# A change to a kernel

A Trainium2 kernel in raw Bass. Each change is traced through the code before it is run; then its result is given, and at the end why.

## The inputs

From the reference program:

~~~python
kernel_name = 'mk_adaln_ffn_d1_seqx_r8_d5fad7'
~~~

The reference program's inputs, by name, type and shape:

~~~text
x: float32 [16, 128, 128]
cond_64: float32 [16, 64]
mask_BxS_bf1: bool [16, 128]
L0_cond_g_norm: float32 [128]
L0_cond_Wq: float32 [128, 1024]
L0_cond_Wkv: float32 [128, 128]
L0_cond_q_scale: float32 [64]
L0_cond_k_scale: float32 [64]
L0_cond_null_attn_bias: float32 [16]
L0_cond_w0: float32 [1, 128]
L0_cond_b0: float32 [128]
L0_cond_g0: float32 [128]
L0_cond_w1: float32 [128, 128]
L0_cond_b1: float32 [128]
L0_cond_g1: float32 [128]
L0_cond_w2: float32 [128, 16]
L0_cond_b2: float32 [16]
L0_cond_Wout: float32 [1024, 128]
L0_cond_g_out: float32 [128]
L0_ffn_sg: float32 [352, 128]
L0_ffn_su: float32 [352, 128]
L0_ffn_sd: float32 [128, 352]
L0_ffn_rg: float32 [7, 352, 128]
L0_ffn_ru: float32 [7, 352, 128]
L0_ffn_rd: float32 [7, 128, 352]
L0_ffn_wr: float32 [7, 128]
L0_ffn_rb: float32 [7]
~~~

## The kernel

This version passes the check below. Parts that the changes do not touch are left out, as marked.

~~~python
from contextlib import ExitStack
import concourse.bass as bass
from concourse import mybir
ALU = mybir.AluOpType
ACT = mybir.ActivationFunctionType
AX_X = mybir.AxisListType.X
F32 = mybir.dt.float32
F32R = mybir.dt.float32r
I32 = mybir.dt.int32
U32 = mybir.dt.uint32
P = 128
NEG = -1e30
EPS = 1e-5
NORM_GUARD_SQ = 1e-24
RSQRT_MAGIC = 0x5F3759DF
def need(eng, sem, value):
    if not isinstance(value, int) or value > 0:
        eng.wait_ge(sem, value)
def adaln_ffn_kernel(nc: bass.Bass, x, cond, mask, g_norm, wq, wkv, q_scale, k_scale, null_bias, w0, b0, g0,
                     w1, b1, g1, w2, b2, wout, g_out, shared_gate, shared_up, shared_down, routed_gate, routed_up, routed_down, router_w, router_bias, out):
    NB, S, D = x.shape
    H = null_bias.shape[0]
    DH = cond.shape[1]
    HD = H * DH
    NE, I, _ = routed_gate.shape
    assert S == P and D == P and 2 * DH == P
    SCALE = 8.0
    KEYS = S + 1
    HC = 4
    NCH = H // HC
    QT = HD // P
    HALF = QT // 2
# ... lines 33 to 40 stand in the diff
    PAIR = 2 * P
    E = NE + 1
    EARLY, LATE = range(4), range(4, NE + 1)
    TOP = 2
    ROUTED = (TOP * NB * S + NE * (P - 1)) // P
# ... lines 46 to 51 stand in the diff
    with ctx:
        def sb(name, shape, dt=F32):
            return ctx.enter_context(nc.sbuf_tensor(name, shape, dt))
        def sem(name):
            return ctx.enter_context(nc.semaphore(name))
        def shared(tile, at, *shape, parts=P):
            n = 1
            for k in shape:
                n *= k
            dims = " ".join(f"d{k}" for k in range(len(shape)))
# ... lines 62 to 68 stand in the diff
        xn = sb("xn", [P, NB, D])
        xnT = sb("xnT", [P, NB * S])
# ... lines 71 to 75 left out
        stat = sb("stat", [P, 8, 32])
# ... lines 77 to 82 left out
        bias = sb("bias", [P, H, KEYS])
        biasm_space = sb("biasm_space", [P, 2 * H * KEYS])
        BIASM_FREE = 2 * ICH * IC + 2 * ICH * P
        biasm = shared(biasm_space, 0, 2, H, KEYS)
        kdup = shared(biasm_space, 0, NB + 1, 2, DH)
        madd = sb("madd", [P, NB, KEYS])
# ... lines 89 to 98 left out
        q_space = sb("q_space", [P, 2 * QT * P])
# ... lines 100 to 110 left out
        p_space = sb("p_space", [P, 2 * H * KEYS])
# ... lines 112 to 120 left out
        o_space = sb("o_space", [P, 2 * HD])
        oT_space = sb("oT_space", [P, 2 * QT * P])
        oT = shared(oT_space, 0, 2, QT * P)
        GRAW, DRAW = 2 * ICH * D, ICH * IC
# ... lines 125 to 132 stand in the diff
        DT = sb("DT", [IC, E, ICH, D])
        YT = xnT
# ... lines 135 to 139 left out
        router_sb = sb("router_sb", [NE, D])
        router_wT = sb("router_wT", [P, NE + 1])
        rbr = sb("rbr", [P, NE])
        iota7 = sb("iota7", [P, NE])
        iota_tile = sb("iota_tile", [P, ROUTED])
# ... lines 145 to 151 stand in the diff
        chosen = shared(o_space, 2 * NB * NE, TOP, NB, NE)
        load = shared(o_space, 4 * NB * NE, NB, NE)
# ... lines 154 to 172 stand in the diff
        dest_ring = sb("dest_ring", [P, RING], U32)
        result = shared(oT_space, 0, RING, D)
        result_in = (xn, xnT[:, :].rearrange("p (b d) -> p b d", b=NB))
        gor = sb("gor", [P, D])
        dma_x = [sem(f"dma_x{g}") for g in range(NB // 4)]
        dma_wq, dma_scales, dma_mask, dma_mlp0, dma_mlp, dma_rows, dma_null, dma_wo = (sem(n) for n in (
# ... lines 179 to 181 left out
        const_made, pool_step, dve_step = (sem(n) for n in ("const_made", "pool_step", "dve_step"))
        mask_made, null_made, null_turned, null_kept = (sem(n) for n in ("mask_made", "null_made", "null_turned", "null_kept"))
        expert_turned, expert_kept, expert_split, expert_low, expert_down = (sem(n) for n in (
# ... lines 185 to 187 left out
        biasm_made, scored, biased, maxed, exped, inv_made, p_normed = (sem(n) for n in (
            "biasm_made", "scored", "biased", "maxed", "exped", "inv_made", "p_normed"))
        p_turned, p_kept, pn_turned, pn_kept, mixed, oT_kept, y_made, y_kept = (sem(n) for n in (
            "p_turned", "p_kept", "pn_turned", "pn_kept", "mixed", "oT_kept", "y_made", "y_kept"))
        yh_made, yl_made, gate_made, up_made, silu_made, h_made, h_turned, hT_kept, down_made, down_kept, fin_made = (
            sem(n) for n in ("yh_made", "yl_made", "gate_made", "up_made", "silu_made", "h_made", "h_turned",
# ... lines 194 to 211 stand in the diff
            return ap.unsqueeze(2).to_broadcast([ap.shape[0], ap.shape[1], n])
        def row(v, n=P):
            return bass.AP(v.tensor, v.offset, [[0, n], [1, v.shape[-1]]])
# ... lines 215 to 220 stand in the diff
            def single(u):
                step(u, u % RING, u // RING, lambda k: None if not 0 <= u - k < TILES else
# ... lines 223 to 255 left out
        def _(sp):
# ... lines 257 to 271 left out
            sp.wait_ge(hrev_made, 1)
            sp.wait_ge(const_made, CONSTS)
            sp.dma_start(bias_dram, hrevT[:, :]).then_inc(bias_stored, 16)
            sp.wait_ge(bias_stored, 16)
            sp.dma_start(bias[:, :, 0:S], bass.AP(bias_dram.tensor, 0, [[1, P], [2 * P, H], [1, S]])).then_inc(bias_loaded, 16)
# ... lines 277 to 296 stand in the diff
                sp.dma_start(out[4 * g:4 * g + 4, :, :].rearrange("b s d -> s b d"),
                             xs[:, 4 * g:4 * g + 4, :]).then_inc(out_stored, 16)
            sp.wait_ge(out_stored, 16 * (NB // 4))
        @block.gpsimd
        def _(pool):
            done = 0
            def own(ins):
                nonlocal done
                done += 1
                ins.then_inc(pool_step, 1)
                pool.wait_ge(pool_step, done)
            own(nc.gpsimd.memset(ident[:, :], 0.0))
            nc.gpsimd.affine_select(out=ident[:, :], in_=ident[:, :], compare_op=ALU.not_equal, fill=1.0, base=0,
                                    pattern=[[-1, P]], channel_multiplier=1).then_inc(const_made, 1)
            own(nc.gpsimd.memset(hsel[:, :, :], 1.0))
            own(nc.gpsimd.affine_select(out=hsel[:, :, :], in_=hsel[:, :, :], compare_op=ALU.is_ge, fill=0.0, base=0,
                                        pattern=[[2 * DH, QT // GROUPS], [-DH, P // GROUPS]], channel_multiplier=1))
            nc.gpsimd.affine_select(out=hsel[:, :, :], in_=hsel[:, :, :], compare_op=ALU.is_ge, fill=0.0, base=DH - 1,
                                    pattern=[[-2 * DH, QT // GROUPS], [DH, P // GROUPS]], channel_multiplier=-1).then_inc(const_made, 1)
# ... lines 316 to 321 stand in the diff
                nc.gpsimd.memset(d[:, I:ICH * IC], 0.0).then_inc(const_made, 1)
            nc.gpsimd.memset(KB[:, :, :, :], 0.0).then_inc(const_made, 1)
            nc.gpsimd.memset(hrevT[:, P:2 * P], NEG).then_inc(const_made, 1)
            nc.gpsimd.memset(fill_row[:, 0:DEST_AT], 0.0).then_inc(const_made, 1)
            nc.gpsimd.memset(madd[:, :, S:KEYS], 0.0).then_inc(const_made, 1)
            nc.gpsimd.memset(ints[:, 0, :], 1).then_inc(const_made, 1)
            nc.gpsimd.memset(ints[:, 1, :], RSQRT_MAGIC).then_inc(const_made, 1)
            nc.gpsimd.memset(fill_row[:, DEST_AT:ROW].bitcast(I32), NOWHERE).then_inc(const_made, 1)
            nc.gpsimd.iota(iota_tile[:, :], pattern=[[1, ROUTED]], base=0, channel_multiplier=0,
                           allow_small_or_imprecise_dtypes=True).then_inc(const_made, 1)
# ... lines 332 to 360 left out
            def step(t, p, on):
# ... lines 362 to 368 left out
                def norm_p(c, back):
                    if on(back):
# ... lines 371 to 374 left out
                        nc.gpsimd.tensor_tensor(v, v, spread(inv[:, b % 2, heads], KEYS), ALU.mult).then_inc(p_normed, 1)
# ... lines 376 to 379 left out
                add_mask(3, 2)
# ... lines 381 to 406 stand in the diff
                    out=result_dram[:, :], out_offset=bass.IndirectOffsetOnAxis(ap=dest_ring[:, m:m + 1], axis=0),
                    in_=result[:, m, :], in_offset=None, bounds_check=TOP * NB * S - 1,
# ... lines 409 to 411 left out
        ma, va, ta, ra = (stat[:, k, 0:NB] for k in range(4))
# ... lines 413 to 427 left out
        def _(act):
# ... lines 429 to 479 left out
            for g in range(1, NB // 4, 2):
                act.wait_ge(k_turned, g + 1)
                for k in range(2):
                    rows = slice(k * DH, (k + 1) * DH)
                    last = nc.scalar.activation(KB[rows, 4 * g:4 * g + 4, k, 0:S],
                                                bank[g % 4][rows, :].rearrange("p (b n) -> p b n", b=4), ACT.Copy,
                                                scale=kq[rows, 2:3])
                last.then_inc(kT_odd_kept, 1)
# ... lines 488 to 497 stand in the diff
                    if on(0):
                        half = slice(c * HALF * P, (c + 1) * HALF * P)
                        act.wait_ge(q_made, 2 * t + c + 1)
                        need(act, scored, NCH * (t - 2) + 2 * c + 2)
                        nc.scalar.activation(qT[:, p, half].rearrange("p (k s) -> p k s", k=HALF),
                                             bank[4][:, :].rearrange("p (k s) -> p k s", k=HALF)[:, :, ::-1], ACT.Copy).then_inc(q_kept, 1)
# ... lines 504 to 534 left out
                def keep_sums():
                    if on(0):
                        act.wait_ge(sumsq_made, t + 1)
                        nc.scalar.activation(sums_sb[:, :], bank[7][:, 0:P], ACT.Copy).then_inc(sums_kept, 1)
                def keep_oT(g, back):
                    if on(back):
                        b = t - back
                        act.wait_ge(mixed, NCH * b + 2 * (g + 1))
# ... lines 543 to 555 stand in the diff
                prepare(0)
# ... lines 557 to 561 left out
                keep_pT(3)
# ... lines 563 to 578 stand in the diff
                    act.wait_ge(h_turned, n + 1)
                    need(act, down_made, n - 1)
                    nc.scalar.activation(hT[:, (m - 3) % 2, :], bank[4 + (m - 3) % 2][0:IC, 0:ICH * P],
                                         ACT.Copy).then_inc(hT_kept, 1)
# ... lines 583 to 598 left out
        def _(dve):
            done = 0
            def own(ins):
                nonlocal done
                done += 1
                ins.then_inc(dve_step, 1)
                dve.wait_ge(dve_step, done)
# ... lines 606 to 695 left out
            last.then_inc(kT_kept, 1)
            dve.wait_ge(dma_rows, 16 * ROW_DMAS)
            nc.vector.tensor_copy(bias[:, :, S], nullb[:, :]).then_inc(nullb_made, 1)
            def low_expert(e):
                for k in range(2):
# ... lines 701 to 725 stand in the diff
                    if on(1):
                        n = NCH * (t - 1) + c
# ... lines 728 to 747 left out
                def invert(c, back):
                    if on(back):
                        b = t - back
                        dve.wait_ge(exped, NCH * b + c + 1)
                        heads = slice(c * HC, (c + 1) * HC)
                        nc.vector.reciprocal(inv[:, b % 2, heads], den[:, b % 2, heads]).then_inc(inv_made, 1)
                def prepare(k):
                    if t < 2:
                        low_expert(LATE[2 * t + k])
# ... lines 757 to 763 stand in the diff
                        def link(ins):
# ... lines 765 to 770 left out
                        link(nc.vector.tensor_scalar(norm_in[:, 0, 0:H].rearrange("p (i j r) -> p i j r", j=GROUPS, r=2),
# ... lines 772 to 783 stand in the diff
                invert(1, 1)
                scores(3)
# ... lines 786 to 833 stand in the diff
                own(nc.vector.tensor_tensor(tiles_up[:, 1 - side, EPAD:EPAD + NE], tiles_up[:, side, EPAD:EPAD + NE],
# ... lines 835 to 857 stand in the diff
                    if kind(0) == "routed":
                        r = u - NB
                        dve.wait_ge(rows_loaded[m], 16 * (lap - NB // RING + 1))
# ... lines 861 to 900 left out
        def _(pe):
            def turn(out, in_):
                n = in_.shape[0]
                return nc.tensor.transpose(out, in_, ident[0:n, 0:n])
            def mm(out, a, b, start, stop):
                return nc.tensor.matmul(out, a, b, start=start, stop=stop, skip_group_check=True)
# ... lines 907 to 960 left out
            for b in range(NB + 1):
# ... lines 962 to 966 left out
                if b % 4 == 3 or b == NB:
                    last.then_inc(k_turned, 1)
# ... lines 969 to 971 left out
            pe.wait_ge(dma_wo, 16)
# ... lines 973 to 978 stand in the diff
                    if on(back):
                        b = t - back
                        n = NCH * b + c
                        pe.wait_ge(q_kept, 2 * b + 1 + c // 2)
                        if n == 0:
                            pe.wait_ge(kT_kept, NB // 8 + 1)
# ... lines 985 to 1060 left out
                def turn_sums():
                    if on(0):
                        pe.wait_ge(sums_kept, t + 1)
                        turn(bank[7][:, P:2 * P], sums_sb[:, :]).then_inc(sums_turned, 1)
# ... lines 1065 to 1067 left out
                scores(0, 1)
                scores(1, 1)
# ... lines 1070 to 1075 stand in the diff
                scores(2, 1)
                mix(1, 2)
                sum_squares()
                turn_p(3)
                scores(3, 1)
# ... lines 1081 to 1110 stand in the diff
                if kind(0) == "routed":
                    r = u - NB
                    pe.wait_ge(rows_loaded[m], 16 * (lap - NB // RING + 1))
                    pe.wait_ge(yl_made, u)
                    turn(bank[6][:, 0:P], rows_in[:, m, 0:D]).then_inc(tile_turned, 1)
# ... lines 1116 to 1135 left out
                if kind(2):
                    n, q = u - 2, (m - 2) % 2
                    pe.wait_ge(h_made, n + 1)
                    need(pe, hT_kept, n - 1)
# ... lines 1140 to 1146 stand in the diff
        'L0_cond_k_scale', 'L0_cond_null_attn_bias', 'L0_cond_w0', 'L0_cond_b0', 'L0_cond_g0', 'L0_cond_w1',
        'L0_cond_b1', 'L0_cond_g1', 'L0_cond_w2', 'L0_cond_b2', 'L0_cond_Wout', 'L0_cond_g_out', 'L0_ffn_sg',
# ... lines 1149 to 1168 left out
~~~

## The check

Each version is built for the chip and then run in the instruction-level simulator with its race detector on. The run must end, and the outputs must be finite and agree with the reference within bounds. A version can fail by a data race, a semaphore race, a deadlock, NaN or inf, wrong values, a read of memory that it has not written, or a refusal by the build. The simulator fills memory that was never written with NaN and refuses most reads of bytes that still belong to an earlier tile.

## Change 1, to the kernel above

~~~diff
--- before.py
+++ after.py
@@ -33,8 +33,9 @@
     GROUPS = 4
     STAGES = 3
     Y_FIRST = NB - 4
+    PARTS = (range(0, Y_FIRST), range(Y_FIRST, NB))
     CHAIN = 11
-    CONSTS = 21
+    CONSTS = 22
     MLP0_DMAS, MLP_DMAS, ROW_DMAS, SCALE_DMAS, EXPERT_DMAS = 3, 5, 4, 5, 5
     ICH = 3
     IC = P
@@ -46,6 +47,9 @@
     TILES = NB + ROUTED
     SHARE_AT, DEST_AT, ROW = D, D + 1, D + 2
     NOWHERE = 1 << 20
+    REGION = NB * S
+    SENT = NE * NB + ROUTED - TOP * NB
+    FILLS = 4
     RING = 4
     LAPS = (TILES - NB - RING) // RING
     ctx = ExitStack()
@@ -62,7 +66,7 @@
             return tile[0:parts, at:at + n].rearrange(f"p ({dims}) -> p {dims}", **{f"d{k}": v for k, v in enumerate(shape)})
         bank = [ctx.enter_context(nc.psum_tensor(f"bank{i}", [P, 512], F32)) for i in range(8)]
         bias_dram = nc.dram_tensor("bias_rows", (H, 2 * P), F32, kind="Internal").ap()
-        sent_dram = nc.dram_tensor("sent_rows", (ROUTED * P, ROW), F32, kind="Internal").ap()
+        sent_dram = nc.dram_tensor("sent_rows", (SENT * P, ROW), F32, kind="Internal").ap()
         result_dram = nc.dram_tensor("result_rows", (TOP * NB * S, D), F32, kind="Internal").ap()
         ident = sb("ident", [P, P])
         xs = sb("xs", [P, NB, D])
@@ -125,8 +129,12 @@
         graw = tuple(shared(tile, at, 2, ICH, D, parts=IC) for tile, at in ((oT_space, 0), (oT_space, GRAW), (o_space, 2 * DRAW)))
         draw = tuple(shared(tile, at, DRAW) for tile, at in ((o_space, 0), (o_space, DRAW), (oT_space, 2 * GRAW)))
         y_sb = xn
-        y_squares = xnT[:, :].rearrange("p (b d) -> p b d", b=NB)
-        send = (shared(p_space, 0, NB, ROW), shared(biasm_space, BIASM_FREE, NB, ROW))
+        y_bst = stat[:, 4:7, :].rearrange("p a n -> p (a n)").rearrange("p (b n) -> p b n", b=NB)
+        y_mv = stat[:, 7, :].rearrange("p (b n) -> p b n", b=NB)
+        def rows_in_tile(tile, n):
+            return tile[:, :, :].rearrange("p a b -> p (a b)")[:, 0:n * ROW].rearrange("p (b c) -> p b c", c=ROW)
+        send = ((rows_in_tile(bias, Y_FIRST), rows_in_tile(madd, Y_FIRST)),
+                (shared(p_space, 0, NB - Y_FIRST, ROW), shared(p_space, (NB - Y_FIRST) * ROW, NB - Y_FIRST, ROW)))
         whole = (shared(p_space, H * KEYS + (NB + 1) * DH, 2, I), shared(biasm_space, (NB + 1) * 2 * DH, 2, I))
         GH = sb("GH", [P, E, 2, I], F32R)
         GL = sb("GL", [P, E, 2, I], F32R)
@@ -145,7 +153,7 @@
         fill_row = sb("fill_row", [P, ROW])
         dest = sb("dest", [P, TOP, NB], I32)
         share = sb("share", [P, 4, NB])
-        PAD = NB // 2
+        PADS = (8, 2)
         EPAD = 4
         L = shared(o_space, 0, NB, NE)
         equal = shared(o_space, NB * NE, NB, NE)
@@ -154,19 +162,24 @@
         totals = shared(o_space, 5 * NB * NE, NB, NE)
         place = shared(o_space, 6 * NB * NE, NB, NE)
         placed = shared(o_space, 7 * NB * NE, TOP, NB, NE)
-        run_up = shared(o_space, 9 * NB * NE, 2, PAD + NB, NE)
-        tiles_up = shared(o_space, 12 * NB * NE, 2, EPAD + NE)
+        run_up = (shared(o_space, 9 * NB * NE, 2, PADS[0] + Y_FIRST, NE), shared(o_space, 12 * NB * NE, 2, PADS[1] + NB - Y_FIRST, NE))
+        tiles_up = shared(o_space, 13 * NB * NE, 2, EPAD + NE)
+        before = shared(o_space, 14 * NB * NE, P)
+        ones = shared(o_space, 14 * NB * NE + P, P)
         best = sb("best", [P, 2, NB])
         tiles_of = sb("tiles_of", [P, NE])
         tiles_int = sb("tiles_int", [P, 2, NE], I32)
         row_of = sb("row_of", [P, TOP, NB])
         row_index = sb("row_index", [P, TOP, NB], U32)
         passed = shared(q_space, 0, ROUTED, NE - 1)
-        before = shared(q_space, 2 * P, P)
-        ones = shared(q_space, 3 * P, P)
+        passed_on = shared(q_space, 2 * P, ROUTED, NE - 1)
         tile_float = shared(q_space, 4 * P + RING * ROW + 2 * ROUTED, ROUTED)
         TABLE = -(-ROUTED // RING) * RING + 2 * RING
         tile_expert = sb("tile_expert", [P, TABLE], I32)
+        tile_skip = shared(q_space, 4 * P + RING * ROW + 3 * ROUTED, ROUTED)
+        skipped = sb("skipped", [P, NE])
+        tile_row = sb("tile_row", [P, ROUTED], I32)
+        eoff = sb("eoff", [P, NE])
         rows_in = shared(q_space, 4 * P, RING, ROW)
         share_of = shared(q_space, 4 * P + RING * ROW, ROUTED)
         dest_of = shared(q_space, 4 * P + RING * ROW + ROUTED, ROUTED).bitcast(U32)
@@ -194,18 +207,20 @@
                              "hT_kept", "down_made", "down_kept", "fin_made"))
         biasm_first = sem("biasm_first")
         sums_kept, sums_turned = sem("sums_kept"), sem("sums_turned")
-        (rows_filled, rows_sent, sort_consts, load_made, ranks_made, table_made, row_index_made, send0_made, send1_made,
+        (rows_filled, rows_sent, sort_consts, load_made, ranks_made, table_made, row_index_made,
          tile_turned, dest_kept) = (sem(n) for n in (
-             "rows_filled rows_sent sort_consts load_made ranks_made table_made row_index_made send0_made send1_made "
+             "rows_filled rows_sent sort_consts load_made ranks_made table_made row_index_made "
              "tile_turned dest_kept").split())
+        y_scaled = sem("y_scaled")
+        send_made = [[sem(f"send_made{k}{m}") for m in range(TOP)] for k in range(len(PARTS))]
         rows_loaded = [sem(f"rows_loaded{m}") for m in range(RING)]
         result_sent = [sem(f"result_sent{m}") for m in range(RING)]
         result_loaded = [sem(f"result_loaded{g}") for g in range(NB // 4)]
         (mlp_normed, mlp_active, mlp_turned, mlp_kept, mlp_made, hrev_made, w_scaled, x_shifted, x_stats, x_normed,
-         x_turned, xT_kept, kv_made, v_kept, kq_made, nullb_made, k_squared, k_normed, k_turned, kT_kept, kT_odd_kept, y_centred, y_squared, y_normed,
+         x_turned, xT_kept, kv_made, v_kept, kq_made, nullb_made, k_squared, k_normed, k_turned, kT_kept, kT_odd_kept, y_normed,
          y_turned, yT_kept, router_turned, router_kept, logits_made, gap_made, gap_exped) = (sem(n) for n in (
              "mlp_normed mlp_active mlp_turned mlp_kept mlp_made hrev_made w_scaled x_shifted x_stats x_normed "
-             "x_turned xT_kept kv_made v_kept kq_made nullb_made k_squared k_normed k_turned kT_kept kT_odd_kept y_centred y_squared y_normed "
+             "x_turned xT_kept kv_made v_kept kq_made nullb_made k_squared k_normed k_turned kT_kept kT_odd_kept y_normed "
              "y_turned yT_kept router_turned router_kept logits_made gap_made gap_exped").split())
         block = ctx.enter_context(nc.Block())
         def spread(ap, n):
@@ -215,6 +230,7 @@
         def run_steps(eng, step):
             for t in range(NB + STAGES):
                 step(t, t % 2, lambda k, t=t: 0 <= t - k < NB)
+        y_bank = (3, 0, 1, 2)
         def turned_bank(t, c):
             return (5, 0, 1, 2)[c] if t == NB + 1 else 5
         def run_tiles(eng, step):
@@ -277,20 +293,30 @@
             for e in LATE:
                 sp.wait_ge(expert_turned, 3 * (e - len(graw) + 1))
                 load_expert(sp, e, e % len(graw))
-            sp.dma_start(sent_dram.rearrange("(t p) c -> p t c", p=P),
-                         fill_row[:, :].unsqueeze(1).to_broadcast([P, ROUTED, ROW])).then_inc(rows_filled, 16)
-            def load_rows(r, m):
-                sp.dma_start(rows_in[:, m, :], sent_dram[bass.ds(r * P, P), :]).then_inc(rows_loaded[m], 16)
+            for k in range(FILLS):
+                tiles = range(k * SENT // FILLS, (k + 1) * SENT // FILLS)
+                sp.dma_start(sent_dram[tiles.start * P:tiles.stop * P, :].rearrange("(t p) c -> p t c", p=P),
+                             fill_row[:, :].unsqueeze(1).to_broadcast([P, len(tiles), ROW])).then_inc(rows_filled, 16)
+            row_regs = [sp.alloc_register(f"row_reg{m}") for m in range(RING)]
+            def find_rows(r, n):
+                sp.load(row_regs[0:n], tile_row[0:1, bass.ds(r, n)])
+                return [sp.snap(reg, min_val=0, max_val=(SENT - 1) * P) for reg in row_regs[0:n]]
+            def load_rows(at, m):
+                sp.dma_start(rows_in[:, m, :], sent_dram[bass.ds(at, P), :]).then_inc(rows_loaded[m], 16)
+            sp.wait_ge(table_made, 1)
             sp.wait_ge(rows_sent, 16 * TOP * NB)
-            for r in range(RING):
-                load_rows(r, r)
+            found = find_rows(0, RING)
+            for m in range(RING):
+                load_rows(found[m], m)
             with sp.Fori(0, (ROUTED - RING) // RING) as i:
+                found = find_rows(RING * i + RING, RING)
                 for m in range(RING):
                     sp.wait_ge(dest_kept, RING * i + (m + 1))
-                    load_rows(RING * i + (RING + m), m)
+                    load_rows(found[m], m)
+            found = find_rows(ROUTED - ROUTED % RING, ROUTED % RING)
             for r in range(ROUTED - ROUTED % RING, ROUTED):
                 sp.wait_ge(dest_kept, r - RING + 1)
-                load_rows(r, r % RING)
+                load_rows(found[r % RING], r % RING)
             load_results(sp, 0)
             for g in range(NB // 4):
                 sp.wait_ge(fin_made, g + 1)
@@ -316,6 +342,8 @@
             nc.gpsimd.iota(pos[:, :], pattern=[[0, 1]], base=P - 1, channel_multiplier=-1,
                            allow_small_or_imprecise_dtypes=True).then_inc(const_made, 1)
             nc.gpsimd.iota(iota7[:, :], pattern=[[1, NE]], base=0, channel_multiplier=0,
+                           allow_small_or_imprecise_dtypes=True).then_inc(const_made, 1)
+            nc.gpsimd.iota(eoff[:, :], pattern=[[REGION, NE]], base=0, channel_multiplier=0,
                            allow_small_or_imprecise_dtypes=True).then_inc(const_made, 1)
             nc.gpsimd.memset(vsel[:, :, :], 0.0).then_inc(const_made, 1)
             for d in draw:
@@ -381,26 +409,30 @@
                 norm_p(0, 2)
                 add_mask(1, 0)
                 norm_p(1, 2)
+                if t == 4:
+                    pool.wait_ge(expert_turned, 3 * E)
+                    nc.gpsimd.memset(ones[:, :], 1.0).then_inc(sort_consts, 1)
+                    for k in range(len(PARTS)):
+                        nc.gpsimd.memset(run_up[k][:, :, :, :], 0.0).then_inc(sort_consts, 1)
+                    nc.gpsimd.memset(tiles_up[:, :, :], 0.0).then_inc(sort_consts, 1)
+                    pool.wait_ge(sort_consts, 4)
+                    nc.gpsimd.affine_select(out=before[:, :], in_=ones[:, :], compare_op=ALU.is_gt, fill=0.0, base=0,
+                                            pattern=[[1, P]], channel_multiplier=-1).then_inc(sort_consts, 1)
             run_steps(pool, step)
-            pool.wait_ge(y_kept, NB)
-            nc.gpsimd.memset(ones[:, :], 1.0).then_inc(sort_consts, 1)
-            nc.gpsimd.memset(run_up[:, :, :, :], 0.0).then_inc(sort_consts, 1)
-            nc.gpsimd.memset(tiles_up[:, :, :], 0.0).then_inc(sort_consts, 1)
-            pool.wait_ge(sort_consts, 3)
-            nc.gpsimd.affine_select(out=before[:, :], in_=ones[:, :], compare_op=ALU.is_gt, fill=0.0, base=0,
-                                    pattern=[[1, P]], channel_multiplier=-1).then_inc(sort_consts, 1)
-            pool.wait_ge(sort_consts, 4)
-            pool.wait_ge(y_normed, 2)
-            nc.gpsimd.tensor_copy(send[0][:, :, 0:D], y_sb[:, :, :]).then_inc(send0_made, 1)
-            pool.wait_ge(rows_filled, 16)
-            pool.wait_ge(row_index_made, 1)
-            for k, made in ((0, send0_made), (1, send1_made)):
-                pool.wait_ge(made, 3)
-                for b in range(NB):
-                    need(pool, down_kept, min((k * NB + b - 6) // 2, NB - 3))
-                    nc.gpsimd.indirect_dma_start(
-                        out=sent_dram[:, :], out_offset=bass.IndirectOffsetOnAxis(ap=row_index[:, k, b:b + 1], axis=0),
-                        in_=send[k][:, b, :], in_offset=None).then_inc(rows_sent, 16)
+            pool.wait_ge(sort_consts, 5)
+            pool.wait_ge(biasm_first, 2 * NB)
+            pool.wait_ge(biasm_made, 2 * NB)
+            pool.wait_ge(y_normed, Y_FIRST // 4)
+            nc.gpsimd.tensor_copy(send[0][0][:, :, 0:D], y_sb[:, 0:Y_FIRST, :]).then_inc(send_made[0][0], 1)
+            pool.wait_ge(rows_filled, 16 * FILLS)
+            for k, batches in enumerate(PARTS):
+                pool.wait_ge(row_index_made, k + 1)
+                for n in range(TOP):
+                    pool.wait_ge(send_made[k][n], 3)
+                    for b in batches:
+                        nc.gpsimd.indirect_dma_start(
+                            out=sent_dram[:, :], out_offset=bass.IndirectOffsetOnAxis(ap=row_index[:, n, b:b + 1], axis=0),
+                            in_=send[k][n][:, b - batches.start, :], in_offset=None).then_inc(rows_sent, 16)
             def send_result(r, m):
                 pool.wait_ge(down_kept, r + (NB + 1))
                 nc.gpsimd.indirect_dma_start(
@@ -488,10 +520,9 @@
             keep_expert(act, EARLY[-1])
             act.wait_ge(null_turned, 1)
             nc.scalar.activation(null_out[:, :], bank[7][0:H, 0:D], ACT.Copy).then_inc(null_kept, 1)
-            def square_y(k):
-                b = slice(0, Y_FIRST) if k == 0 else slice(Y_FIRST, NB)
-                act.wait_ge(y_centred, k + 1)
-                nc.scalar.activation(y_squares[:, b, :], y_sb[:, b, :], ACT.Square).then_inc(y_squared, 1)
+            def keep_yT(g):
+                act.wait_ge(y_turned, g + 1)
+                nc.scalar.activation(YT[:, g * 512:(g + 1) * 512], bank[y_bank[g]][:, :], ACT.Copy).then_inc(yT_kept, 1)
             def step(t, p, on):
                 q = 1 - p
                 def keep_q(c):
@@ -543,13 +574,13 @@
                         need(act, y_made, b - 1)
                         nc.scalar.activation(oT[:, b % 2, g * HALF * P:(g + 1) * HALF * P].rearrange("p (k s) -> p k s", k=HALF),
                                              bank[6][:, :].rearrange("p (k s) -> p k s", k=HALF)[:, :, ::-1], ACT.Copy).then_inc(oT_kept, 1)
+                if t == NB + 2:
+                    keep_yT(2)
                 keep_q(0)
                 keep_pT(0)
                 square_q(0)
                 keep_oT(1, 3)
                 exp(3, 2)
-                if t == NB + 1:
-                    square_y(0)
                 keep_pT(1)
                 keep_q(1)
                 square_q(1)
@@ -563,16 +594,23 @@
                 keep_pn()
                 prepare(1)
                 exp(2, 1)
+                if t == NB + 1:
+                    keep_yT(0)
+                    keep_yT(1)
             run_steps(act, step)
-            for g in range(NB // 4):
-                if g == Y_FIRST // 4:
-                    square_y(1)
-                act.wait_ge(y_turned, g + 1)
-                nc.scalar.activation(YT[:, g * 512:(g + 1) * 512], bank[g % 4][:, :], ACT.Copy).then_inc(yT_kept, 1)
-            act.wait_ge(y_normed, 2)
-            nc.scalar.activation(send[1][:, :, 0:D], y_sb[:, :, :], ACT.Copy).then_inc(send1_made, 1)
-            act.wait_ge(gap_made, 1)
-            nc.scalar.activation(share[:, 1, :], share[:, 3, :], ACT.Exp).then_inc(gap_exped, 1)
+            def weigh(k):
+                b = slice(PARTS[k].start, PARTS[k].stop)
+                act.wait_ge(gap_made, k + 1)
+                nc.scalar.activation(share[:, 1, b], share[:, 3, b], ACT.Exp).then_inc(gap_exped, 1)
+            act.wait_ge(biasm_first, 2 * NB)
+            act.wait_ge(biasm_made, 2 * NB)
+            act.wait_ge(y_normed, Y_FIRST // 4)
+            nc.scalar.activation(send[0][1][:, :, 0:D], y_sb[:, 0:Y_FIRST, :], ACT.Copy).then_inc(send_made[0][1], 1)
+            weigh(0)
+            keep_yT(Y_FIRST // 4)
+            for m in range(TOP):
+                nc.scalar.activation(send[1][m][:, :, 0:D], y_sb[:, Y_FIRST:NB, :], ACT.Copy).then_inc(send_made[1][m], 1)
+            weigh(1)
             def step(u, m, lap, kind):
                 if kind(3):
                     n = u - 3
@@ -701,25 +739,82 @@
                     dve.wait_ge(expert_kept, 2 * e + k + 1)
                     nc.vector.tensor_tensor(GL[:, e, k, :], bank[5 + k][:, 0:I], GH[:, e, k, :].bitcast(F32),
                                             ALU.subtract).then_inc(expert_low, 1)
-            def y_part(k):
-                return slice(0, Y_FIRST) if k == 0 else slice(Y_FIRST, NB)
-            def centre_y(k):
-                b = y_part(k)
+            def scale_y(g):
+                for b in range(4 * g, 4 * g + 4):
+                    last = nc.vector.tensor_scalar(y_sb[:, b, :], y_sb[:, b, :], y_mv[:, b, 0:1], ra[:, b:b + 1], ALU.subtract, ALU.mult)
+                last.then_inc(y_scaled, 1)
+            def gain_y(g):
+                dve.wait_ge(y_scaled, g + 1)
+                b = slice(4 * g, 4 * g + 4)
+                nc.vector.tensor_tensor(y_sb[:, b, :], y_sb[:, b, :], gor[:, :].unsqueeze(1).to_broadcast([P, 4, D]),
+                                        ALU.mult).then_inc(y_normed, 1)
+            def norm_y(k):
+                b = slice(PARTS[k].start, PARTS[k].stop)
                 dve.wait_ge(y_kept, b.stop)
-                own(nc.vector.tensor_reduce(ma[:, b], y_sb[:, b, :], AX_X, ALU.add))
-                own(nc.vector.tensor_scalar(ma[:, b], ma[:, b], 1.0 / D, None, ALU.mult))
-                nc.vector.tensor_tensor(y_sb[:, b, :], y_sb[:, b, :], spread(ma[:, b], D), ALU.subtract).then_inc(y_centred, 1)
-            def scale_y(k):
-                b = y_part(k)
-                dve.wait_ge(y_squared, k + 1)
-                own(nc.vector.tensor_reduce(va[:, b], y_squares[:, b, :], AX_X, ALU.add))
-                own(nc.vector.tensor_scalar(va[:, b], va[:, b], 1.0 / D, EPS, ALU.mult, ALU.add))
+                for n in PARTS[k]:
+                    last = nc.vector.bn_aggr(y_mv[:, n, :], y_bst[:, n, :])
+                own(last)
+                own(nc.vector.tensor_scalar(va[:, b], y_mv[:, b, 1], EPS, None, ALU.add))
                 own(rsqrt(ra[:, b], va[:, b], ta[:, b], own))
-                own(nc.vector.tensor_tensor(y_sb[:, b, :], y_sb[:, b, :], spread(ra[:, b], D), ALU.mult))
-            def gain_y(k):
-                b = y_part(k)
-                nc.vector.tensor_tensor(y_sb[:, b, :], y_sb[:, b, :], gor[:, :].unsqueeze(1).to_broadcast([P, b.stop - b.start, D]),
-                                        ALU.mult).then_inc(y_normed, 1)
+                groups = range(b.start // 4, b.stop // 4)
+                for g in groups:
+                    scale_y(g)
+                    if g > groups.start:
+                        gain_y(g - 1)
+                gain_y(groups.stop - 1)
+            def choose(k):
+                b, n = slice(PARTS[k].start, PARTS[k].stop), len(PARTS[k])
+                dve.wait_ge(logits_made, k + 1)
+                lb, eb = L[:, b, :], equal[:, b, :]
+                own(nc.vector.tensor_tensor(lb, bank[5][:, 0:NB * NE].rearrange("p (b e) -> p b e", b=NB)[:, b, :],
+                                            rbr[:, :].unsqueeze(1).to_broadcast([P, n, NE]), ALU.add))
+                for m in range(TOP):
+                    own(nc.vector.tensor_reduce(best[:, m, b], lb, AX_X, ALU.max))
+                    own(nc.vector.tensor_tensor(eb, lb, spread(best[:, m, b], NE), ALU.is_equal))
+                    own(nc.vector.scalar_tensor_tensor(eb, eb, -float(NE),
+                                                       iota7[:, :].unsqueeze(1).to_broadcast([P, n, NE]), ALU.mult, ALU.add))
+                    own(nc.vector.tensor_reduce(share[:, 0, b], eb, AX_X, ALU.min))
+                    own(nc.vector.tensor_tensor(chosen[:, m, b, :], eb, spread(share[:, 0, b], NE), ALU.is_equal))
+                    if m == 0:
+                        own(nc.vector.scalar_tensor_tensor(lb, chosen[:, 0, b, :], 2 * NEG, lb, ALU.mult, ALU.add))
+                nc.vector.tensor_tensor(load[:, b, :], chosen[:, 0, b, :], chosen[:, 1, b, :], ALU.add).then_inc(load_made, 1)
+                nc.vector.tensor_tensor(share[:, 3, b], best[:, 1, b], best[:, 0, b], ALU.subtract).then_inc(gap_made, 1)
+            def mark(k):
+                b = slice(PARTS[k].start, PARTS[k].stop)
+                for m in range(TOP):
+                    nc.vector.tensor_copy(send[k][m][:, :, DEST_AT].bitcast(I32), dest[:, m, b]).then_inc(send_made[k][m], 1)
+            def rank(k):
+                b, n = slice(PARTS[k].start, PARTS[k].stop), len(PARTS[k])
+                up, pad = run_up[k], PADS[k]
+                dve.wait_ge(sort_consts, 5)
+                dve.wait_ge(ranks_made, k + 1)
+                tot = bank[6][:, (2 * k + 1) * P:(2 * k + 1) * P + n * NE].rearrange("p (b e) -> p b e", b=n)
+                base = eoff[:, :] if k == 0 else run_up[0][:, 0, PADS[0] + Y_FIRST - 1, :]
+                nc.vector.tensor_copy(totals[:, b, :], tot)
+                nc.vector.tensor_tensor(up[:, 0, pad, :], tot[:, 0, :], base, ALU.add)
+                own(nc.vector.tensor_copy(up[:, 0, pad + 1:pad + n, :], tot[:, 1:n, :]))
+                own(nc.vector.tensor_tensor(place[:, b, :], bank[6][:, 2 * k * P:2 * k * P + n * NE].rearrange("p (b e) -> p b e", b=n),
+                                            totals[:, b, :], ALU.subtract))
+                side, far = 0, 1
+                while far < n:
+                    own(nc.vector.tensor_tensor(up[:, 1 - side, pad:pad + n, :], up[:, side, pad:pad + n, :],
+                                                up[:, side, pad - far:pad - far + n, :], ALU.add))
+                    side, far = 1 - side, 2 * far
+                assert side == 0
+                own(nc.vector.tensor_tensor(place[:, b, :], place[:, b, :], up[:, side, pad:pad + n, :], ALU.add))
+                for m in range(TOP):
+                    last = nc.vector.tensor_tensor(placed[:, m, b, :], chosen[:, m, b, :], place[:, b, :], ALU.mult)
+                own(last)
+                own(nc.vector.tensor_reduce(row_of[:, :, b], placed[:, :, b, :], AX_X, ALU.add))
+                nc.vector.tensor_copy(row_index[:, :, b], row_of[:, :, b]).then_inc(row_index_made, 1)
+                return side
+            def share_out(k):
+                b = slice(PARTS[k].start, PARTS[k].stop)
+                dve.wait_ge(gap_exped, k + 1)
+                own(nc.vector.tensor_scalar(share[:, 2, b], share[:, 1, b], 1.0, None, ALU.add))
+                own(nc.vector.reciprocal(share[:, 2, b], share[:, 2, b]))
+                nc.vector.tensor_copy(send[k][0][:, :, SHARE_AT], share[:, 2, b]).then_inc(send_made[k][0], 1)
+                nc.vector.tensor_tensor(send[k][1][:, :, SHARE_AT], share[:, 2, b], share[:, 1, b], ALU.mult).then_inc(send_made[k][1], 1)
             def step(t, p, on):
                 q = 1 - p
                 def scores(c):
@@ -757,7 +852,8 @@
                 def keep_y():
                     if on(3):
                         dve.wait_ge(y_made, t - 2)
-                        nc.vector.tensor_copy(y_sb[:, t - 3, :], bank[7][:, 0:D]).then_inc(y_kept, 1)
+                        nc.vector.tensor_copy(y_sb[:, t - 3, :], bank[7][:, 0:D])
+                        nc.vector.bn_stats(y_bst[:, t - 3, :], bank[7][:, 0:D]).then_inc(y_kept, 1)
                 def norms():
                     if on(0):
                         links = 0
@@ -772,12 +868,16 @@
                                                      sums.rearrange("p j (i r) -> p i j r", r=2), NORM_GUARD_SQ, None, ALU.max))
                         rsqrt(rn[:, p, :], norm_in[:, 0, 0:H], norm_in[:, 1, 0:H], link).then_inc(rnorm_made, 1)
                         assert links == CHAIN
-                if t == NB + 1:
-                    centre_y(0)
                 scores(0)
                 scores(1)
                 invert(3, 2)
                 prepare(0)
+                if t == NB + 1:
+                    dve.wait_ge(router_turned, 1)
+                    nc.vector.tensor_copy(router_wT[:, 0:NE], bank[3][:, 0:NE]).then_inc(router_kept, 1)
+                    norm_y(0)
+                if t == NB + 2:
+                    choose(0)
                 keep_y()
                 invert(0, 1)
                 scores(2)
@@ -786,48 +886,18 @@
                 norms()
                 prepare(1)
                 invert(2, 1)
-                if t == NB + 1:
-                    scale_y(0)
-                if t == NB + 2:
-                    gain_y(0)
             run_steps(dve, step)
-            dve.wait_ge(router_turned, 1)
-            nc.vector.tensor_copy(router_wT[:, 0:NE], bank[4][:, 0:NE]).then_inc(router_kept, 1)
-            centre_y(1)
-            scale_y(1)
-            gain_y(1)
-            for k in range(TOP):
-                nc.vector.tensor_copy(send[k][:, :, DEST_AT].bitcast(I32), dest[:, k, :]).then_inc((send0_made, send1_made)[k], 1)
-            dve.wait_ge(logits_made, 1)
-            own(nc.vector.tensor_tensor(L[:, :, :], bank[5][:, 0:NB * NE].rearrange("p (b e) -> p b e", b=NB),
-                                        rbr[:, :].unsqueeze(1).to_broadcast([P, NB, NE]), ALU.add))
-            for k in range(TOP):
-                own(nc.vector.tensor_reduce(best[:, k, :], L[:, :, :], AX_X, ALU.max))
-                own(nc.vector.tensor_tensor(equal[:, :, :], L[:, :, :], spread(best[:, k, :], NE), ALU.is_equal))
-                own(nc.vector.scalar_tensor_tensor(equal[:, :, :], equal[:, :, :], -float(NE),
-                                                   iota7[:, :].unsqueeze(1).to_broadcast([P, NB, NE]), ALU.mult, ALU.add))
-                own(nc.vector.tensor_reduce(share[:, 0, :], equal[:, :, :], AX_X, ALU.min))
-                own(nc.vector.tensor_tensor(chosen[:, k, :, :], equal[:, :, :], spread(share[:, 0, :], NE), ALU.is_equal))
-                if k == 0:
-                    own(nc.vector.scalar_tensor_tensor(L[:, :, :], chosen[:, 0, :, :], 2 * NEG, L[:, :, :], ALU.mult, ALU.add))
-            nc.vector.tensor_tensor(load[:, :, :], chosen[:, 0, :, :], chosen[:, 1, :, :], ALU.add).then_inc(load_made, 1)
-            nc.vector.tensor_tensor(share[:, 3, :], best[:, 1, :], best[:, 0, :], ALU.subtract).then_inc(gap_made, 1)
-            dve.wait_ge(sort_consts, 4)
-            dve.wait_ge(ranks_made, 1)
-            tot = bank[7][:, 0:NB * NE].rearrange("p (b e) -> p b e", b=NB)
-            nc.vector.tensor_copy(totals[:, :, :], tot)
-            own(nc.vector.tensor_copy(run_up[:, 0, PAD:PAD + NB, :], tot))
-            own(nc.vector.tensor_tensor(place[:, :, :], bank[6][:, 0:NB * NE].rearrange("p (b e) -> p b e", b=NB),
-                                        totals[:, :, :], ALU.subtract))
-            side, far = 0, 1
-            while far < NB:
-                own(nc.vector.tensor_tensor(run_up[:, 1 - side, PAD:PAD + NB, :], run_up[:, side, PAD:PAD + NB, :],
-                                            run_up[:, side, PAD - far:PAD - far + NB, :], ALU.add))
-                side, far = 1 - side, 2 * far
-            own(nc.vector.tensor_tensor(place[:, :, :], place[:, :, :], run_up[:, side, PAD:PAD + NB, :], ALU.add))
-            own(nc.vector.tensor_scalar(tiles_int[:, 0, :], run_up[:, side, PAD + NB - 1, :], float(P - 1), None, ALU.add))
+            for k in range(len(PARTS)):
+                if k > 0:
+                    norm_y(k)
+                    choose(k)
+                mark(k)
+                side = rank(k)
+                share_out(k)
+            own(nc.vector.scalar_tensor_tensor(tiles_int[:, 0, :], run_up[1][:, side, PADS[1] + NB - Y_FIRST - 1, :], float(P - 1), eoff[:, :],
+                                               ALU.add, ALU.subtract))
             own(nc.vector.tensor_scalar(tiles_int[:, 1, :], tiles_int[:, 0, :], P.bit_length() - 1, None, ALU.logical_shift_right))
-            nc.vector.tensor_copy(tiles_of[:, :], tiles_int[:, 1, :])
+            nc.vector.tensor_scalar(skipped[:, :], tiles_int[:, 1, :], -float(P), float(REGION), ALU.mult, ALU.add)
             own(nc.vector.tensor_copy(tiles_up[:, 0, EPAD:EPAD + NE], tiles_int[:, 1, :]))
             side, far = 0, 1
             while far < NE:
@@ -835,23 +905,14 @@
                                             tiles_up[:, side, EPAD - far:EPAD - far + NE], ALU.add))
                 side, far = 1 - side, 2 * far
             ends = tiles_up[:, side, EPAD:EPAD + NE]
-            own(nc.vector.tensor_tensor(tiles_of[:, :], ends, tiles_of[:, :], ALU.subtract))
-            own(nc.vector.scalar_tensor_tensor(place[:, :, :], tiles_of[:, :].unsqueeze(1).to_broadcast([P, NB, NE]), float(P),
-                                               place[:, :, :], ALU.mult, ALU.add))
-            for k in range(TOP):
-                last = nc.vector.tensor_tensor(placed[:, k, :, :], chosen[:, k, :, :], place[:, :, :], ALU.mult)
-            own(last)
-            own(nc.vector.tensor_reduce(row_of[:, :, :], placed[:, :, :, :], AX_X, ALU.add))
-            nc.vector.tensor_copy(row_index[:, :, :], row_of[:, :, :]).then_inc(row_index_made, 1)
-            dve.wait_ge(gap_exped, 1)
-            own(nc.vector.tensor_scalar(share[:, 2, :], share[:, 1, :], 1.0, None, ALU.add))
-            own(nc.vector.reciprocal(share[:, 2, :], share[:, 2, :]))
-            nc.vector.tensor_copy(send[0][:, :, SHARE_AT], share[:, 2, :]).then_inc(send0_made, 1)
-            nc.vector.tensor_tensor(send[1][:, :, SHARE_AT], share[:, 2, :], share[:, 1, :], ALU.mult).then_inc(send1_made, 1)
             own(nc.vector.tensor_tensor(passed[:, :, :], spread(iota_tile[:, :], NE - 1),
                                         ends[:, 0:NE - 1].unsqueeze(1).to_broadcast([P, ROUTED, NE - 1]), ALU.is_ge))
-            own(nc.vector.tensor_reduce(tile_float[:, :], passed[:, :, :], AX_X, ALU.add))
-            nc.vector.tensor_scalar(tile_expert[:, RING:RING + ROUTED], tile_float[:, :], 1.0, None, ALU.add).then_inc(table_made, 1)
+            nc.vector.tensor_reduce(tile_float[:, :], passed[:, :, :], AX_X, ALU.add)
+            own(nc.vector.tensor_tensor(passed_on[:, :, :], passed[:, :, :],
+                                        skipped[:, 0:NE - 1].unsqueeze(1).to_broadcast([P, ROUTED, NE - 1]), ALU.mult))
+            own(nc.vector.tensor_reduce(tile_skip[:, :], passed_on[:, :, :], AX_X, ALU.add))
+            nc.vector.tensor_scalar(tile_expert[:, RING:RING + ROUTED], tile_float[:, :], 1.0, None, ALU.add)
+            nc.vector.scalar_tensor_tensor(tile_row[:, :], iota_tile[:, :], float(P), tile_skip[:, :], ALU.mult, ALU.add).then_inc(table_made, 1)
             own(nc.vector.memset(h_sb[:, :, I:ICH * IC], 0.0))
             def step(u, m, lap, kind):
                 if kind(0):
@@ -973,6 +1034,27 @@
             for k in range(QT):
                 last = mm(bank[7][0:H, 0:D], vsel[:, k, :], wo_sb[:, k, :], k == 0, k == QT - 1)
             last.then_inc(null_turned, 1)
+            def turn_y(g):
+                pe.wait_ge(y_normed, g + 1)
+                pe.wait_ge(router_kept, 1)
+                pe.wait_ge(p_kept, NCH * (NB - 1) + max(1, g + 1))
+                for b in range(4 * g, 4 * g + 4):
+                    last = turn(bank[y_bank[g]][:, (b % 4) * P:(b % 4 + 1) * P], y_sb[:, b, :])
+                last.then_inc(y_turned, 1)
+            def logits(g):
+                pe.wait_ge(router_kept, 1)
+                pe.wait_ge(yT_kept, g + 1)
+                for b in range(4 * g, 4 * g + 4):
+                    last = mm(bank[5][:, b * NE:(b + 1) * NE], YT[:, b * P:(b + 1) * P], router_wT[:, 0:NE], True, True)
+                if 4 * g + 4 in (Y_FIRST, NB):
+                    last.then_inc(logits_made, 1)
+            def count(k):
+                pe.wait_ge(load_made, k + 1)
+                pe.wait_ge(sort_consts, 5)
+                b, n = slice(PARTS[k].start, PARTS[k].stop), len(PARTS[k])
+                load_flat = load[:, b, :].rearrange("p b e -> p (b e)")
+                mm(bank[6][:, 2 * k * P:2 * k * P + n * NE], before[:, :], load_flat, True, True)
+                mm(bank[6][:, (2 * k + 1) * P:(2 * k + 1) * P + n * NE], ones[:, :], load_flat, True, True).then_inc(ranks_made, 1)
             def step(t, p, on):
                 q = 1 - p
                 def scores(c, back):
@@ -1070,6 +1152,11 @@
                 turn_p(1)
                 queries(1)
                 prepare(0)
+                if t == NB + 1:
+                    pe.wait_ge(biased, NCH * NB)
+                    turn(bank[3][:, 0:NE], router_sb[:, :]).then_inc(router_turned, 1)
+                if t == NB + 2:
+                    logits(2)
                 project()
                 turn_p(2)
                 mix(0, 2)
@@ -1081,30 +1168,25 @@
                 turn_sums()
                 turn_pn()
                 prepare(1)
+                if t == NB + 1:
+                    turn_y(0)
+                    turn_y(1)
                 mix(2, 2)
+                if t == NB + 1:
+                    turn_y(2)
+                    logits(0)
+                    logits(1)
             run_steps(pe, step)
-            turn(bank[4][:, 0:NE], router_sb[:, :]).then_inc(router_turned, 1)
-            for batches in (range(Y_FIRST), range(Y_FIRST, NB)):
-                pe.wait_ge(y_normed, 1 if batches.start == 0 else 2)
-                for b in batches:
-                    last = turn(bank[b // 4][:, (b % 4) * P:(b % 4 + 1) * P], y_sb[:, b, :])
-                    if b % 4 == 3:
-                        last.then_inc(y_turned, 1)
-                pe.wait_ge(router_kept, 1)
-                for b in batches:
-                    if b % 4 == 0:
-                        pe.wait_ge(yT_kept, b // 4 + 1)
-                    last = mm(bank[5][:, b * NE:(b + 1) * NE], YT[:, b * P:(b + 1) * P], router_wT[:, 0:NE], True, True)
-            last.then_inc(logits_made, 1)
-            pe.wait_ge(load_made, 1)
-            pe.wait_ge(sort_consts, 4)
-            load_flat = load[:, :, :].rearrange("p b e -> p (b e)")
-            mm(bank[6][:, 0:NB * NE], before[:, :], load_flat, True, True)
-            mm(bank[7][:, 0:NB * NE], ones[:, :], load_flat, True, True).then_inc(ranks_made, 1)
+            pe.wait_ge(oT_kept, 2 * NB)
+            count(0)
+            turn_y(3)
+            logits(3)
+            count(1)
             expert_of = {}
             expert_regs = [pe.alloc_register(f"expert_reg{k}") for k in range(2 * RING)]
             def step(u, m, lap, kind):
                 if m == 0 and (not isinstance(u, int) or u >= NB) and kind(0) != "shared":
+                    pe.wait_ge(table_made, 1)
                     pe.load(expert_regs, tile_expert[0:1, bass.ds(u - NB, 2 * RING)])
                     for at in range(-3, RING - 1):
                         expert_of[at] = pe.snap(expert_regs[at + RING], min_val=1, max_val=NE)
@@ -1140,7 +1222,6 @@
                     for c in range(ICH):
                         last = turn(bank[4 + q][0:IC, c * P:(c + 1) * P], h_sb[:, q, c * IC:(c + 1) * IC])
                     last.then_inc(h_turned, 1)
-            pe.wait_ge(table_made, 1)
             pe.wait_ge(expert_split, 4 * len(EARLY))
             run_tiles(pe, step)
 _INS = ['x', 'cond_64', 'mask_BxS_bf1', 'L0_cond_g_norm', 'L0_cond_Wq', 'L0_cond_Wkv', 'L0_cond_q_scale',
~~~

### Trace

**1. Hunks.**
- Constants: `PARTS` is (0..Y_FIRST, Y_FIRST..NB), `CONSTS` goes 21 to 22, plus `REGION`, `SENT`, `FILLS`; `sent_dram` grows.
- Statistics of y move to `stat` rows 4..7. `send` moves to `bias`, `madd` and `p_space`.
- Sort scratch in `o_space` is split per part. `before` and `ones` move there from `q_space`. New: `passed_on`, `tile_skip`, `skipped`, `tile_row`, `eoff`.
- Semaphores: `y_scaled` and `send_made[k][m]` in; `send0_made`, `send1_made`, `y_centred`, `y_squared` out.
- SP: four fills, and row loads through registers.
- Pool: sort constants at `t == 4`, sends in two parts.
- ACT: `keep_yT` inside the last steps, then send copies and `weigh`.
- DVE: `norm_y`, `choose`, `mark`, `rank`, `share_out`.
- PE: `turn_y`, `logits`, `count`; the `table_made` wait moves to the register load.

**2. Shapes.** Four y groups fill 512-column banks, so NB = 16 and Y_FIRST = 12. `iota7` and `EPAD = 4` suggest NE = 7; four chunks of `HC = 4` give H = 16. ROUTED = (4096+889)//128 = 38; SENT = 112+38-32 = 118.
- `o_space` (2048 words): run_up[0] 1008..1288, run_up[1] 1344..1428, tiles_up 1456..1478, before 1568..1696, ones 1696..1824. No overlap.
- `q_space`: passed 0..228, passed_on 256..484, rows_in 512..1032, share_of 1032, dest_of 1070, tile_float 1108, tile_skip 1146..1184. Disjoint.
- `bias` and `madd` hold 16·129 = 2064 words; 12·130 = 1560 fits. `y_bst` is 96 = 16·6, `y_mv` is 32 = 16·2.

**3. Row addresses.** Does a tile's row stay under `max_val=(SENT - 1) * P`? A tile in expert e gets t·128 plus the sum over passed experts of (2048 - 128·tiles), which is 2048e + 128(t - start). The last expert holds at most 2048 rows, so the first six take at least 16 tiles; t = 37 gives 96+21 = 117 tiles, exactly SENT-1. Fills cover 0-29, 29-59, 59-88, 88-118, so partial tiles read `fill_row`. Loads: 0..3, then i = 0..7 gives 4..35, then 36 and 37 with `found[0]`, `found[1]`. `rows_filled` is awaited at its full 64.

**4. Prefix sums.** Part 0: far = 1,2,4,8, four rounds, side 0, pad 8. Part 1: far = 1,2, side 0, pad 2. Both satisfy `assert side == 0`. `eoff` enters once at element 0; part 1's base is run_up[0]'s last element. `tiles_int` subtracts `eoff` again, leaving counts. Pads are zeroed under `sort_consts`: ones 1, run_up 2, tiles_up 1, before 1 = 5, matching the waits. Values stay below 2^24.

**5. Statistics.** `keep_y` copies bank 7 and then runs `bn_stats` with the `y_kept` increment, so bank 7 is released after both reads; the PSUM page of the Trainium skill calls VectorE's queue strict FIFO. `norm_y` waits `y_kept` 12 or 16, and `own(last)` precedes the read of `y_mv`. `scale_y` increments `y_scaled`; `gain_y(g)` waits g+1. `y_normed` reaches 4. Prologue users of `stat` rows 4..7 are left out.

**6. PSUM at t = 17.** The router goes to bank 3 after `biased` 64. At t = 17 turned p uses `(5, 0, 1, 2)[c]`, and y_bank is (3,0,1,2). `turn_y` waits `p_kept` 60+max(1,g+1): g=1 uses bank 0 (c=1) at 62, g=2 bank 1 at 63, g=3 bank 2 at 64. For g=0, `router_kept` covers bank 3. Logits enter bank 5 after `yT_kept` 1, which ACT posts after `keep_pT(0)` and `keep_pn()`. These agree bank by bank.

**7. Cycle at t = 17 and 18?** DVE waits `router_turned` after `invert(3, 2)`. PE posts it after turn_p(1), whose p needs inverses DVE has already issued. `norm_y(0)` needs y_kept 12, from t = 14. PE's `turn_y(2)` needs y_normed 3, which precedes DVE's `keep_y`. ACT reaches `keep_yT(0)` at its step's end, and PE's `mix(2, 2)` does not wait for it in the printed order. At t = 18 ACT's first act is `keep_yT(2)`, y_turned 3 having been issued at t = 17. PE's `logits(2)` stands before `project()`, so DVE's `choose(0)` before `keep_y` is met.

**8. Tail cycle?** DVE runs mark, rank(0), share_out(0), then norm_y(1). rank(0) needs count(0), which needs load_made 1 and oT_kept 32. share_out(0) needs weigh(0), which needs gap_made 1. PE's turn_y(3) then needs y_normed 4; keep_yT(3), logits(3), choose(1) and count(1) follow. Straight chain.

**9. Bank sharing between parts.** Could PE's logits(3) write bank 5 while DVE reads it? It comes after count(0), hence after load_made 1, hence after choose(0)'s read. count(1) writes bank 6 after load_made 2, which DVE issues after rank(0). Both start and stop every matmul, so a cleared written-bit loses no partial sum.

**10. Moved `table_made`.** On PE the shared tiles no longer wait for `table_made` themselves. The printed bank 6 write in the tiles is the routed turn, after u = NB, where PE has waited `table_made`. `h_turned` uses banks 4 and 5, whose logits DVE read before load_made 2. Gate, up and down banks are left out. The `h_sb` memset on DVE stands after the table, so DVE's part in the tiles follows rank(1).

**11. New send space.** `bias` and `madd`: ACT and Pool wait `biasm_first` and `biasm_made` at 2·NB each. Their increments are left out; 4 chunks × 16 batches split in two gives 32 each, consistent. DVE's `mark(0)` follows its own scores, which consume every biasm. `p_space`: ACT writes after `keep_yT(3)`, hence after PE's last turn_p; DVE's `mark(1)` follows `logits_made` 2. Each `send_made` collects copy, destination and share: 3.

**12. `o_space` at t = 4.** The memsets wait `expert_turned` 3·E, so every staged expert has been read. The attention output goes from bank 6 straight to `oT` in `oT_space`. No printed line uses `o_space` in the steps before `choose(0)`.

**13. Other.** The `down_kept` pacing is dropped from the sends. It guarded no buffer, and 32 × 128 rows is a modest descriptor load. `row_regs` are read through `snap` on each trip, after `table_made`. One added iota matches CONSTS 22. `rows_sent` totals 16·32 in both places.

**14. Weighing.** No printed line opens a fault. The riskiest new access is PE's turned y in banks still holding turned p, closed by `pe.wait_ge(p_kept, NCH * (NB - 1) + max(1, g + 1))`. Next is the early use of `o_space`, closed by `pool.wait_ge(expert_turned, 3 * E)`. Remaining doubt lies in left-out users of `stat`, `o_space` and the tile banks. The forecast is a pass.

Verdict before the run: it passes the check (chance of passing: 80 in 100).

### Result

The version passed the check. It also gave the right result on a Trainium2 chip.

## Why change 1 passed

A near version failed with a semaphore race:

~~~text
SemaphoreRace: Activation (I-1805) increments semaphore 172:send0_made from 3 to 4 and is not ordered after Pool (I-584)'s wait for it >= 3, which can be met by Pool (I-579) (incremented it to 1) and also by this update: on hardware the wait may pass after either.
~~~

From that version to this one:

~~~diff
--- before.py
+++ after.py
@@ -208,9 +208,10 @@
         biasm_first = sem("biasm_first")
         sums_kept, sums_turned = sem("sums_kept"), sem("sums_turned")
-        (rows_filled, rows_sent, sort_consts, load_made, ranks_made, table_made, row_index_made, send0_made, send1_made,
+        (rows_filled, rows_sent, sort_consts, load_made, ranks_made, table_made, row_index_made,
          tile_turned, dest_kept) = (sem(n) for n in (
-             "rows_filled rows_sent sort_consts load_made ranks_made table_made row_index_made send0_made send1_made "
+             "rows_filled rows_sent sort_consts load_made ranks_made table_made row_index_made "
              "tile_turned dest_kept").split())
         y_scaled = sem("y_scaled")
+        send_made = [[sem(f"send_made{k}{m}") for m in range(TOP)] for k in range(len(PARTS))]
         rows_loaded = [sem(f"rows_loaded{m}") for m in range(RING)]
         result_sent = [sem(f"result_sent{m}") for m in range(RING)]
@@ -423,10 +424,10 @@
             pool.wait_ge(biasm_made, 2 * NB)
             pool.wait_ge(y_normed, Y_FIRST // 4)
-            nc.gpsimd.tensor_copy(send[0][0][:, :, 0:D], y_sb[:, 0:Y_FIRST, :]).then_inc(send0_made, 1)
+            nc.gpsimd.tensor_copy(send[0][0][:, :, 0:D], y_sb[:, 0:Y_FIRST, :]).then_inc(send_made[0][0], 1)
             pool.wait_ge(rows_filled, 16 * FILLS)
             for k, batches in enumerate(PARTS):
                 pool.wait_ge(row_index_made, k + 1)
-                for n, made in ((0, send0_made), (1, send1_made)):
-                    pool.wait_ge(made, 3 * (k + 1))
+                for n in range(TOP):
+                    pool.wait_ge(send_made[k][n], 3)
                     for b in batches:
                         nc.gpsimd.indirect_dma_start(
@@ -605,9 +606,9 @@
             act.wait_ge(biasm_made, 2 * NB)
             act.wait_ge(y_normed, Y_FIRST // 4)
-            nc.scalar.activation(send[0][1][:, :, 0:D], y_sb[:, 0:Y_FIRST, :], ACT.Copy).then_inc(send1_made, 1)
+            nc.scalar.activation(send[0][1][:, :, 0:D], y_sb[:, 0:Y_FIRST, :], ACT.Copy).then_inc(send_made[0][1], 1)
             weigh(0)
             keep_yT(Y_FIRST // 4)
-            for n, made in ((0, send0_made), (1, send1_made)):
-                nc.scalar.activation(send[1][n][:, :, 0:D], y_sb[:, Y_FIRST:NB, :], ACT.Copy).then_inc(made, 1)
+            for m in range(TOP):
+                nc.scalar.activation(send[1][m][:, :, 0:D], y_sb[:, Y_FIRST:NB, :], ACT.Copy).then_inc(send_made[1][m], 1)
             weigh(1)
             def step(u, m, lap, kind):
@@ -781,6 +782,6 @@
             def mark(k):
                 b = slice(PARTS[k].start, PARTS[k].stop)
-                for m, made in ((0, send0_made), (1, send1_made)):
-                    nc.vector.tensor_copy(send[k][m][:, :, DEST_AT].bitcast(I32), dest[:, m, b]).then_inc(made, 1)
+                for m in range(TOP):
+                    nc.vector.tensor_copy(send[k][m][:, :, DEST_AT].bitcast(I32), dest[:, m, b]).then_inc(send_made[k][m], 1)
             def rank(k):
                 b, n = slice(PARTS[k].start, PARTS[k].stop), len(PARTS[k])
@@ -813,6 +814,6 @@
                 own(nc.vector.tensor_scalar(share[:, 2, b], share[:, 1, b], 1.0, None, ALU.add))
                 own(nc.vector.reciprocal(share[:, 2, b], share[:, 2, b]))
-                nc.vector.tensor_copy(send[k][0][:, :, SHARE_AT], share[:, 2, b]).then_inc(send0_made, 1)
-                nc.vector.tensor_tensor(send[k][1][:, :, SHARE_AT], share[:, 2, b], share[:, 1, b], ALU.mult).then_inc(send1_made, 1)
+                nc.vector.tensor_copy(send[k][0][:, :, SHARE_AT], share[:, 2, b]).then_inc(send_made[k][0], 1)
+                nc.vector.tensor_tensor(send[k][1][:, :, SHARE_AT], share[:, 2, b], share[:, 1, b], ALU.mult).then_inc(send_made[k][1], 1)
             def step(t, p, on):
                 q = 1 - p
~~~

The easiest place to break was the release of Pool's sends. In the near version `send0_made` counted both parts: part 0 at 3, part 1 at 6. The message states the race: I-584's wait for 3 can be met by Pool I-579's increment and also by I-1805's, which nothing orders after that wait.

The differing lines hold every use of `send0_made`: Pool's only increment of it is `tensor_copy(send[0][0]...)`, so that is I-579, and ACT's only one is its part-1 copy into `send[1][0]`, so that is I-1805. I-1805 stands behind `keep_yT(Y_FIRST // 4)`, hence behind the last `y_normed`, which DVE issues after `mark(0)` and `share_out(0)`. No wait puts it behind Pool's copy. So `mark(0)`, `share_out(0)` and I-1805 can make 3 while the copy is unfinished. Pool's program order does not help: the GPSIMD page of the Trainium skill says that an instruction's completion gates only what waits on its semaphore.

Here `send_made[k][m]` belongs to one part and one choice. Its only increments are the copy, `mark(k)` and `share_out(k)`, three in all, so `pool.wait_ge(send_made[k][n], 3)` needs every one, and ACT's part-1 copy counts in `send_made[1][m]`.

The trace in hindsight. The forecast was right. Step 11 decided it: "Each send_made collects copy, destination and share: 3" is the true count. It did not ask whether part 1's increments could stand in for part 0's, the risk that the split by `k` removes. Step 14 named the turned banks and `o_space` as the riskiest accesses instead.

The highest tile index of 117, the scratch offsets and the sort count of 5 recount correctly.

Steps 5, 7, 10 and 11 leaned partly on left-out lines: prologue users of `stat`, the body of `mix`, the tile banks and the `biasm` increments. The simulator pass settles those for the simulator's checks. The chip run adds a right result there, though not that every order of events is safe.

To carry over. When one batch of work is split into parts that signal from several engines, list for each wait every increment that could meet it. If a later part's increment can stand in for one that the earlier part's wait counts, and is ordered neither after that wait nor after the increments which it counts, a rising threshold on a shared semaphore does not separate the parts.
